# A change to a kernel

A Trainium2 kernel in raw Bass. Each change is traced through the code before it is run; then its result is given, and at the end why.

## The inputs

From the reference program:

~~~python
kernel_name = 'mk_decoder_postln_d4_seqx_r8_c3b6ec'
~~~

The reference program's inputs, by name, type and shape:

~~~text
x: float32 [8, 128, 256]
ctx_1024: float32 [8, 128, 128]
fside_BxSx2_0: float32 [8, 128, 2]
mask_BxS2_bf1: bool [8, 128]
L0_attn_Win: float32 [12320, 256]
L0_attn_Wout: float32 [256, 2048]
L0_attn_A_log: float32 [32]
L0_attn_dt_bias: float32 [32]
L0_attn_conv_w_x: float32 [32, 64, 4]
L0_attn_conv_w_b: float32 [32, 128, 4]
L0_attn_conv_w_c: float32 [32, 128, 4]
L0_xattn_Wq: float32 [256, 256]
L0_xattn_Wkv: float32 [128, 512]
L0_xattn_Wout: float32 [256, 256]
L0_xattn_bout: float32 [256]
L0_ffn_Wr: float32 [256, 8]
L0_ffn_br: float32 [8]
L0_ffn_Wd: float32 [8, 256, 16]
L0_ffn_bd: float32 [8, 16]
L0_ffn_Wu: float32 [8, 16, 256]
L0_ffn_bu: float32 [8, 256]
L1_attn_W_x: float32 [96, 256]
L1_attn_W_dt: float32 [256, 64]
L1_attn_b_dt: float32 [256]
L1_attn_A_log: float32 [256, 16]
L1_attn_D: float32 [256]
L1_xattn_Wq: float32 [256, 256]
L1_xattn_bq: float32 [256]
L1_xattn_Wk: float32 [128, 256]
L1_xattn_bk: float32 [256]
L1_xattn_Wv: float32 [128, 256]
L1_xattn_bv: float32 [256]
L1_xattn_Wkv_dca: float32 [128, 512]
L1_xattn_bkv_dca: float32 [512]
L1_xattn_qn_w: float32 [16]
L1_xattn_qn_b: float32 [16]
L1_xattn_kn_w: float32 [16]
L1_xattn_kn_b: float32 [16]
L1_xattn_kn_dca_w: float32 [16]
L1_xattn_kn_dca_b: float32 [16]
L1_xattn_Wo: float32 [256, 256]
L1_xattn_bo: float32 [256]
L1_ffn_w1: float32 [704, 256]
L1_ffn_w2: float32 [256, 704]
L1_ffn_w3: float32 [704, 256]
L2_attn_Wq: float32 [256, 256]
L2_attn_bq: float32 [256]
L2_attn_Wk: float32 [256, 256]
L2_attn_bk: float32 [256]
L2_attn_Wv: float32 [256, 256]
L2_attn_bv: float32 [256]
L2_attn_Wo: float32 [256, 256]
L2_attn_bo: float32 [256]
L2_xattn_Wq: float32 [256, 2048]
L2_xattn_Wk: float32 [128, 1024]
L2_xattn_Wv: float32 [128, 1024]
L2_xattn_Wo: float32 [2048, 256]
L2_ffn_weight: float32 [256, 256]
L2_ffn_scale: float32 [256]
L2_ffn_expert_masks: float32 [32, 256, 256]
L2_ffn_router_w: float32 [32, 256]
L3_attn_Wq: float32 [256, 256]
L3_attn_Wk: float32 [256, 256]
L3_attn_Wv: float32 [256, 256]
L3_attn_Wo: float32 [256, 256]
L3_xattn_Wq: float32 [256, 256]
L3_xattn_Wkv: float32 [128, 512]
L3_xattn_Wout: float32 [256, 256]
L3_xattn_bout: float32 [256]
L3_ffn_w_gate: float32 [704, 256]
L3_ffn_w_up: float32 [704, 256]
L3_ffn_w_down: float32 [256, 704]
L3_ffn_up_reorder_index: int32 [256]
L3_ffn_down_reorder_index: int32 [704]
~~~

## The kernel

This version passes the check below. Parts that the changes do not touch are left out, as marked.

~~~python
from collections import namedtuple
from contextlib import ExitStack
import numpy as np
import concourse.bass as bass
from concourse import mybir
F32 = mybir.dt.float32
F32R = mybir.dt.float32r
BF16 = mybir.dt.bfloat16
F16 = mybir.dt.float16
I32 = mybir.dt.int32
U16 = mybir.dt.uint16
ALU = mybir.AluOpType
ACT = mybir.ActivationFunctionType
AX = mybir.AxisListType
P = 128
B = 8
D = 256
DC = D // P
T = B * P
SSM_H = 32
DCA = 16
RANK, NS = 64, 16
HID = 704
# ... lines 24 to 28 left out
        self.sem = ctx.enter_context(nc.semaphore(name))
        self.base = 0
        self.here = 0
    def up(self, trips=1):
        self.here += trips
        return self.sem
    def at(self, n):
        return n + (self.base + CREDIT + 1)
    def close(self):
        self.base += self.here
        self.here = 0
class Chain:
    def __init__(self, nc, ctx, name):
        self.sem = ctx.enter_context(nc.semaphore(name))
        self.n = 0
        self.loop = None
    def then(self, eng, ins):
        self.n += 1
        ins.then_inc(self.sem, 1)
        eng.wait_ge(self.sem, self.n if self.loop is None else self.loop + self.n)
    def enter(self, i, per_trip):
        self.before, self.per_trip = self.n, per_trip
# ... lines 51 to 88 left out
SUBLAYERS = ["L0_attn", "L0_xattn", "L0_ffn", "L1_attn", "L1_xattn", "L1_ffn",
# ... lines 90 to 121 left out
        E, _, R = i[pre + "Wd"].shape
# ... lines 123 to 143 left out
    return np.concatenate([x, b, c], axis=1).transpose(0, 2, 1, 3)
def ssm_weights(w):
    n = SSM_H // 2
    wx, wz, wb, wc, _ = np.split(w, np.cumsum([SSM_H * 64, SSM_H * 64, SSM_H * P, SSM_H * P]))
# ... lines 148 to 158 left out
def constants():
# ... lines 160 to 164 left out
    angle = np.zeros((P, P), f)
    for q in range(2):
        angle[q] = np.where(c // 4 == q, freq[(c // 2) % 2], 0) * np.where(c % 2 == 0, -1, 1)
# ... lines 168 to 182 left out
def layout(parts):
    at, out = 0, {}
    for name, a in parts:
        out[name] = (at, a.shape[1])
        at += a.shape[1]
    return out, at
def joined(parts):
    return np.ascontiguousarray(np.concatenate([a if a.shape[0] == P else padded(a) for _, a in parts], axis=1))
ARENA = (4608, 10240)
# ... lines 192 to 198 stand in the diff
    "state_ready", "read_ready", "added", "mask_loaded0", "mask_loaded1", "mask_loaded2", "mask_loaded3",
    "expert_ready", "product_ready", "product_taken", "weights0", "weights1", "split_ready", "raw_ready", "tap_ready",
    "conv_ready", "conv_silu", "x_turned", "dtx_ready", "z_psum", "z_ready", "pair_ready", "decay_psum",
    "decays_ready", "cb_psum", "mixed_ready", "y_part", "y_copied", "square_ready", "gated_ready", "squares_summed",
# ... lines 203 to 206 left out
class Program:
    def __init__(self, nc, dram, layouts, out, ctx):
        self.nc, self.dram, self.layouts, self.out = nc, dram, layouts, out
        sb = lambda name, shape, dt=F32: ctx.enter_context(nc.sbuf_tensor(name, shape, dt))
        self.psum = ctx.enter_context(nc.psum_tensor("psum", [P, 8 * 512], F32))
        self.bank = [self.psum[:, n * 512:(n + 1) * 512] for n in range(8)]
        self.X = sb("X", [P, B, D])
        self.XT = sb("XT", [P, DC, T])
        self.ctxT = sb("ctxT", [P, T])
        self.arena = [sb(f"arena{n}", [P, ARENA[n]]) for n in range(2)]
        self.const = sb("const", [P, layouts["const"][1]])
        self.const16 = sb("const16", [P, 10 * P], BF16)
        self.cos = sb("cos", [P, T])
        self.sin = sb("sin", [P, T])
        self.tiny = sb("tiny", [P, 8])
        self.signals = {name: Signal(nc, ctx, name) for name in SIGNALS}
        self.s = namedtuple("Signals", SIGNALS)(*(self.signals[name] for name in SIGNALS))
        self.dve_chain = Chain(nc, ctx, "dve_chain")
        self.act_chain = Chain(nc, ctx, "act_chain")
        self.pool_chain = Chain(nc, ctx, "pool_chain")
        self.sub = 0
    def c(self, name):
        at, n = self.layouts["const"][0][name]
        return self.const[:, at:at + n]
    def c16(self, name):
        at, n = CONST16[name]
        return self.const16[:, at:at + n]
    def w(self, name):
        at, n = self.layouts[SUBLAYERS[self.sub]][0][name]
# ... lines 236 to 238 left out
    def close(self):
        for s in self.signals.values():
            s.close()
    def load_next(self, sync):
        nxt = self.sub + 1
        if nxt in self.subs and self.layouts[SUBLAYERS[nxt]][1]:
            n = self.layouts[SUBLAYERS[nxt]][1]
            sync.dma_start(self.arena[nxt % 2][:, :n], self.dram[SUBLAYERS[nxt]]).then_inc(
                self.s.weights_loaded.up(16), 16)
            self.weights_total = self.s.weights_loaded.at(self.s.weights_loaded.here - 1)
def prime(p, block):
    @block.sync
    def _(sync):
        for sig in p.signals.values():
# ... lines 253 to 272 stand in the diff
                cols = slice(q * P, (q + 1) * P)
# ... lines 274 to 286 stand in the diff
                if b % 2:
                    ins.then_inc(s.xT_psum.up(), 1)
        @block.scalar
        def _(act):
            for j in range(B // 2):
                act.wait_ge(s.xT_psum.sem, s.xT_psum.at(j))
                xT_out(nc.scalar.copy, p, j, p.bank[j])
    p.close()
# ... lines 295 to 300 stand in the diff
        sb = lambda name, shape, dt=F32: ctx.enter_context(nc.sbuf_tensor(f"{name}_{p.sub}", shape, dt))
        OT = sb("OT", [P, B, DC, P]) if O is not None else None
# ... lines 303 to 307 left out
        added = sb("added", [P, B, D]) if y is not None or O is not None else None
        J = B // 2
        src = p.X if added is None else added
        @block.sync
        def _(sync):
            if p.weights_total is not None:
                sync.wait_ge(s.weights_loaded.sem, p.weights_total)
            if last:
                for j in range(J):
                    sync.wait_ge(s.x_ready.sem, s.x_ready.at(j))
                    sync.wait_ge(s.x_odd_ready.sem, s.x_odd_ready.at(j))
                    sync.dma_start(p.out[:, 2 * j:2 * j + 2, :], p.X[:, 2 * j:2 * j + 2, :]).then_inc(s.stored.up(16), 16)
                sync.wait_ge(s.stored.sem, s.stored.at(s.stored.here - 1))
        @block.tensor
        def _(pe):
            def turn_O(j):
# ... lines 324 to 326 left out
                        ins = nc.tensor.transpose(bank[4 + j][:, k * P:(k + 1) * P], O[:, b, c * P:(c + 1) * P], p.c("ident"))
                ins.then_inc(s.oT_psum.up(), 1)
            def products(j):
                if O is not None:
                    pe.wait_ge(s.oT_ready.sem, s.oT_ready.at(j))
                if y is not None:
                    ins = y(j, bank)
                else:
                    wo = p.wc("wo", DC)
                    for b in (2 * j, 2 * j + 1):
                        for c in range(DC):
# ... lines 338 to 343 stand in the diff
                        k = b % 2 * DC + c
                        ins = nc.tensor.transpose(bank[4 + j][:, k * P:(k + 1) * P], p.X[:, b, c * P:(c + 1) * P], p.c("ident"))
                ins.then_inc(s.xT_psum.up(), 1)
            if O is not None:
# ... lines 348 to 357 left out
        def _(act):
            def O_out(j):
                act.wait_ge(s.oT_psum.sem, s.oT_psum.at(j))
                nc.scalar.copy(OT[:, 2 * j:2 * j + 2, :, :].rearrange("p b c t -> p (b c t)"), bank[4 + j][:, :]
                               ).then_inc(s.oT_ready.up(), 1)
# ... lines 363 to 366 left out
            for j in range(J + 2):
                if j < J:
                    if O is not None and j + 2 < J:
                        O_out(j + 2)
                    act.wait_ge(s.moments_ready.sem, s.moments_ready.at(j))
                    nc.scalar.activation(deviation[:, 2 * j:2 * j + 2], moments[:, 2 * j:2 * j + 2, 1], ACT.Sqrt, bias=p.tiny[:, 0:1]
                                         ).then_inc(s.deviation_ready.up(), 1)
                if 1 <= j <= J:
                    b = 2 * j - 1
                    act.wait_ge(s.shift_ready.sem, s.shift_ready.at(j - 1))
# ... lines 377 to 408 left out
        def _(pool):
            if bias is not None:
                both = bias.rearrange("p (o n) -> p o n", o=1).broadcast_to([P, 2, D])
                for j in range(J):
                    nc.gpsimd.tensor_tensor(p.X[:, 2 * j:2 * j + 2, :], p.X[:, 2 * j:2 * j + 2, :], both, ALU.add
                                            ).then_inc(s.bias_added.up(), 1)
# ... lines 415 to 420 left out
        for kind, _, eng in kinds:
# ... lines 422 to 433 left out
def project(p, QT, KT, V, rope, cross, scale, biased, heads):
    nc, s, bank = p.nc, p.s, p.bank
# ... lines 436 to 444 left out
    with ExitStack() as ctx, nc.Block(no_gpsimd_drain=True) as block:
        turned = ctx.enter_context(nc.sbuf_tensor(f"turned_{p.sub}", [P, 2, 512], F32))
# ... lines 447 to 451 left out
        def _(pool):
            nc.gpsimd.memset(by_head[:, :, :, 0, hd], 1.0)
            nc.gpsimd.memset(V[:, :, heads * (hd + 1):], 0.0)
        @block.sync
        def _(sync):
            p.load_next(sync)
# ... lines 458 to 475 left out
        def _(act):
            for n, name, k in tiles.of("act"):
                act.wait_ge(s.tile_ready.sem, s.tile_ready.at(n))
                if name == "wv":
                    ins = nc.scalar.copy(values(k), of_head(bank[n % 8][:, :]))
                else:
                    dst = (QT if name == "wq" else KT)[:, k[0], k[1] * 512:(k[1] + 1) * 512]
                    ins = nc.scalar.mul(dst, bank[n % 8][:, :], scale if name == "wq" else 1.0)
                ins.then_inc(s.tile_out_act.up(), 1)
# ... lines 485 to 510 left out
def attend(p, QT, KT, V, O, heads, causal=False, parts=((0, P),), beside=None):
    nc, s, bank = p.nc, p.s, p.bank
# ... lines 513 to 522 left out
    with ExitStack() as ctx, nc.Block(no_gpsimd_drain=True) as block:
        sb = lambda name, shape, dt=F32: ctx.enter_context(nc.sbuf_tensor(f"{name}_{p.sub}", shape, dt))
# ... lines 525 to 535 left out
        half = sb("half", [P, 2, D]) if np_ == 2 else None
# ... lines 537 to 540 left out
        turned = scores[0].bitcast(BF16)[:, 0:P]
        group = lambda r: slice(32 * r, 32 * r + 32)
        @block.sync
        def _(sync):
            sync.dma_start(pick_bits[:, :], p.dram["pick"][:, (np_ - 1) * 4 * P:np_ * 4 * P]).then_inc(s.loaded.up(16), 16)
# ... lines 546 to 562 left out
        def _(pe):
# ... lines 564 to 580 left out
                    ins = nc.tensor.matmul(score_bank(r)[:, :], p.c16("ident"), p.c16("after_row"), start=False, stop=True)
# ... lines 582 to 584 left out
                nc.tensor.transpose(turned, pieces[:, u % 2, :], p.c16("ident")).then_inc(s.limitsT_psum.up(), 1)
# ... lines 586 to 597 left out
                        nc.tensor.matmul(exponents[r][:, :], p.c16("ident"), p.c16("before_row"), start=False, stop=False)
            def limit(u):
                pe.wait_ge(s.limitsT_ready.sem, s.limitsT_ready.at(u))
                for slot in range(4):
                    cols = slice(slot * P, (slot + 1) * P)
# ... lines 603 to 621 left out
            def turn_read(u):
# ... lines 623 to 625 left out
                for k in range(np_):
                    for slot in range(4):
# ... lines 628 to 634 stand in the diff
                if here:
                    turn_limits(u)
# ... lines 637 to 679 left out
        def _(dve):
# ... lines 681 to 706 left out
            for u in range(U + 4):
# ... lines 708 to 713 left out
                if u < U:
# ... lines 715 to 718 left out
                    limit = limits[:, u % 2, :, :, :].rearrange("p r h k -> p r (h k)")
                    then(nc.vector.tensor_copy(piece[:, :, :, 0], limit))
# ... lines 721 to 764 stand in the diff
    with ExitStack() as ctx:
        sb = lambda name, shape, dt=F32: ctx.enter_context(nc.sbuf_tensor(f"{name}_{p.sub}", shape, dt))
        QT, KT, V = sb("QT", [P, DC, T]), sb("KT", [P, DC, T]), sb("V", [P, B, D + heads + 32])
        O = sb("O", [P, B, D])
        project(p, QT, KT, V, rope, cross, float((D // heads) ** -0.5), biased, heads)
        attend(p, QT, KT, V, O, heads, causal)
        epilogue(p, O=O, bias=p.w("bo") if rope or biased else None, last=p.last)
def two_part_attention(p):
    nc, s, bank = p.nc, p.s, p.bank
    H, hd = 16, 16
    n_main = P - DCA
    with ExitStack() as ctx:
        sb = lambda name, shape, dt=F32: ctx.enter_context(nc.sbuf_tensor(f"{name}_{p.sub}", shape, dt))
        QT, KT, V = sb("QT", [P, DC, T]), sb("KT", [P, DC, T]), sb("V", [P, B, 2 * (D + H) + 32])
        O = sb("O", [P, B, D])
        ternary = p.ternary
        with ExitStack() as inner:
# ... lines 782 to 791 left out
            with nc.Block(no_gpsimd_drain=True) as block:
                @block.sync
                def _(sync):
                    p.load_next(sync)
# ... lines 796 to 807 left out
                def _(pe):
                    wq = p.wc("wq", DC)
                    for n, (kind, k) in enumerate(tiles):
# ... lines 811 to 814 left out
                        for b in ((k,) if kind == "v" else (2 * k, 2 * k + 1)):
                            t = slice(b * P, (b + 1) * P)
                            dst = bank[n % 8][:, b % 2 * D:(b % 2 + 1) * D]
# ... lines 818 to 828 left out
                def _(dve):
                    for n, (kind, k) in enumerate(tiles):
# ... lines 831 to 835 left out
                        else:
                            bias = p.w("b" + kind).rearrange("p (o n) -> p o n", o=1).broadcast_to([P, 2, D])
# ... lines 838 to 903 left out
                                ins = nc.tensor.transpose(bank[n][:, at * P:(at + 1) * P], raw[k][:, b, c * P:(c + 1) * P], p.c("ident"))
# ... lines 905 to 908 left out
def grouped_attention(p):
    nc, s, bank = p.nc, p.s, p.bank
    H, KV = 16, 8
# ... lines 912 to 914 left out
        sb = lambda name, shape, dt=F32: ctx.enter_context(nc.sbuf_tensor(name, shape, dt))
# ... lines 916 to 936 left out
        wo = p.wc("wo", H)
# ... lines 938 to 941 left out
        scale = float(P ** -0.5)
        with nc.Block(no_gpsimd_drain=True) as block:
            @block.sync
            def _(sync):
                sync.dma_start(mask_u8[:, :], p.dram["mask_columns"]).then_inc(s.loaded.up(16), 16)
                sync.dma_start(row_u8[:, :], p.dram["mask_row"]).then_inc(s.loaded.up(16), 16)
                sync.dma_start(values[:, :, :], p.dram["ctx_rows"]).then_inc(s.loaded.up(16), 16)
            @block.gpsimd
            def _(pool):
                pool.wait_ge(s.loaded.sem, s.loaded.at(47))
                p.pool_chain.then(pool, nc.gpsimd.tensor_copy(mask[:, :], mask_u8[:, :]))
                nc.gpsimd.tensor_scalar(neg_row[:, :], row_u8[:, :], 1.0, -NEG, ALU.subtract, ALU.mult).then_inc(s.masked_ready.up(), 1)
                nc.gpsimd.tensor_tensor(values[:, :, :], values[:, :, :], mask[:, :].rearrange("p (b o) -> p b o", o=1).broadcast_to([P, B, P]), ALU.mult
                                        ).then_inc(s.operands_ready.up(), 1)
# ... lines 956 to 974 left out
            def _(act):
                nc.scalar.copy(XT_hi[:, :, :], p.XT[:, :, :]).then_inc(s.x_ready.up(), 1)
                for j in range(H // 2):
                    act.wait_ge(s.tile_ready.sem, s.tile_ready.at(j))
                    nc.scalar.activation(M[:, 0, 2 * j:2 * j + 2, :, :].rearrange("p h c n -> p (h c n)"), bank[j][:, :], ACT.Copy, scale=scale
                                         ).then_inc(s.tile_out_act.up(), 1)
                for j in range(0, H // 2, 2):
                    act.wait_ge(s.tile_ready.sem, s.tile_ready.at(H // 2 + j))
                    nc.scalar.copy(onward[:, 2 * j:2 * j + 2, :].rearrange("p h n -> p (h n)"), bank[j][:, :])
# ... lines 984 to 996 left out
        with nc.Block(no_gpsimd_drain=True) as block:
            @block.sync
            def _(sync):
                p.load_next(sync)
                for n, (at, cols, _, _, _) in enumerate(fp8.jobs):
                    if n >= 2:
                        sync.wait_ge(s.wq_ready.sem, s.wq_ready.at(n - 2))
                    sync.dma_start(stage[:, n % 2, :cols], p.dram["L3_ffn"][:, at:at + cols]).then_inc(staged[n % 2].up(16), 16)
# ... lines 1005 to 1034 left out
                        ins = nc.tensor.transpose(psumT[n % 2][:, h * P:(h + 1) * P], probs[:, n % 2, h, :], p.c("ident"))
# ... lines 1036 to 1131 left out
        sb = lambda name, shape, dt=F32: ctx.enter_context(p.nc.sbuf_tensor(name, shape, dt))
        where = p.layouts["L3_ffn"][0]
        self.jobs, self.at, total = [], [], 0
        for which, name in enumerate(("gate", "up", "down")):
# ... lines 1136 to 1142 left out
        self.by = sb("row_by", [P, len(self.jobs)])
# ... lines 1144 to 1148 left out
    then = lambda ins: p.dve_chain.then(dve, ins)
# ... lines 1150 to 1157 left out
    then = lambda ins: p.dve_chain.then(dve, ins)
# ... lines 1159 to 1168 left out
        by = xby[:, rows_].rearrange("p (b o) -> p b o", o=1).broadcast_to([P, 4, D])
        v4 = v.rearrange("p (b n) -> p b n", b=4)
        then(nc.vector.tensor_tensor(v4, p.X[:, rows_, :], by, ALU.mult))
        dst = xq[:, rows_, :].rearrange("p b n -> p (b n)")
# ... lines 1173 to 1179 left out
        sb = lambda name, shape, dt=F32: ctx.enter_context(p.nc.sbuf_tensor(name, shape, dt))
# ... lines 1181 to 1183 left out
        self.sums, self.scale, self.inv = sb("abs_sums", [P, 3]), sb("weight_scale", [P, 3]), sb("weight_inv", [P, 3])
        sub = SUBLAYERS.index("L1_ffn")
# ... lines 1186 to 1193 left out
        then = lambda ins: self.p.dve_chain.then(dve, ins)
# ... lines 1195 to 1201 left out
    nc, s, bank = p.nc, p.s, p.bank
    jobs, top = p.fp8.jobs, p.fp8.top
    with ExitStack() as ctx, nc.Block(no_gpsimd_drain=True) as block:
        sb = lambda name, shape, dt=F32: ctx.enter_context(nc.sbuf_tensor(name, shape, dt))
# ... lines 1206 to 1212 left out
        def _(sync):
            sync.dma_start(index[:, :], p.dram["down_index"]).then_inc(s.loaded.up(16), 16)
# ... lines 1215 to 1218 left out
                nc.vector.tensor_scalar(diag[:K, n, :], p.c("ident")[:K, :], top[:K, n:n + 1], None, ALU.mult).then_inc(s.wq_ready.up(), 1)
# ... lines 1220 to 1233 left out
                    ins = nc.tensor.transpose(wide(n % 2)[:m, k * P:k * P + K], p.fp8.of(n)[:, k * P:k * P + m], p.c16("ident")[:K, :K])
# ... lines 1235 to 1259 left out
def gated_ffn(p, fp8):
    nc, s, bank = p.nc, p.s, p.bank
    with ExitStack() as ctx:
        sb = lambda name, shape, dt=F32: ctx.enter_context(nc.sbuf_tensor(f"{name}_{p.sub}", shape, dt))
# ... lines 1264 to 1273 left out
        up = sb("up", [P, 2, HID])
# ... lines 1275 to 1290 left out
                def _(sync):
                    p.load_next(sync)
                @block.vector
                def _(dve):
                    then_x(dve)
# ... lines 1296 to 1302 left out
        with nc.Block(no_gpsimd_drain=True) as block:
# ... lines 1304 to 1331 left out
                        ins = nc.tensor.transpose(hT_psum[:KH[c], c * P:(c + 1) * P], hq[:, n % 2, c * P:c * P + KH[c]], p.c16("ident"))
# ... lines 1333 to 1370 left out
            def _(dve):
# ... lines 1372 to 1405 left out
                def turned(n):
                    r = n % 2
                    dve.wait_ge(s.hqT_psum.sem, s.hqT_psum.at(n))
                    if n >= 2:
                        dve.wait_ge(s.y_ready.sem, s.y_ready.at(n - 2))
                    nc.vector.tensor_scalar(hqT[:, r, :HC - 1, :].rearrange("p c t -> p (c t)"), hT_psum[:, :(HC - 1) * P], -128.0, None, ALU.max)
                    nc.vector.tensor_scalar(hqT[:KH[-1], r, HC - 1, :], hT_psum[:KH[-1], (HC - 1) * P:HC * P], -128.0, None, ALU.max
                                            ).then_inc(s.hqT_ready.up(), 1)
# ... lines 1414 to 1434 left out
def state_space(p):
    nc, s, bank = p.nc, p.s, p.bank
    PAIRS, TILES, TAPS = SSM_H // 2, 5, 4
    weights_here = (s.weights0, s.weights1)
    with ExitStack() as ctx:
        sb = lambda name, shape, dt=F32: ctx.enter_context(nc.sbuf_tensor("ssm_" + name, shape, dt))
        gated = sb("gated", [P, PAIRS, T])
        at = p.layouts[SUBLAYERS[p.sub + 1]][1]
# ... lines 1443 to 1450 left out
        with ExitStack() as inner:
# ... lines 1452 to 1462 left out
            late = spare(T)
# ... lines 1464 to 1476 left out
            with ExitStack() as first, nc.Block(no_gpsimd_drain=True) as block:
                z_split = [[first.enter_context(nc.sbuf_tensor(f"ssm_z{r}{k}", [P, T], F32R)) for k in range(2)] for r in range(2)]
# ... lines 1479 to 1490 stand in the diff
                    for g in range(4):
# ... lines 1492 to 1502 left out
                def _(pe):
                    def project_z(g, b):
# ... lines 1505 to 1507 left out
                        if n == 0:
                            pe.wait_ge(s.x_ready.sem, s.x_ready.at(1))
# ... lines 1510 to 1512 left out
                        for kw, kx, c in products:
                            ins = nc.tensor.matmul(z_bank(n)[:, :], (XT_hi, XT_lo)[kx][:, c, b * P:(b + 1) * P],
# ... lines 1515 to 1520 stand in the diff
                                                   p.wc("w_dt", DC)[:, c, :], start=(c == 0), stop=(c == DC - 1))
                    ins.then_inc(s.tile_ready.up(), 1)
# ... lines 1523 to 1528 left out
                    ins.then_inc(s.tile_ready.up(), 1)
                    for n in range(16, 32):
                        project_z(n // 8, n % 8)
# ... lines 1532 to 1537 stand in the diff
                    act.wait_ge(s.ln_ready.sem, s.ln_ready.at(0))
                    nc.scalar.activation(u[:, :, :], u[:, :, :], ACT.Exp).then_inc(s.exp_ready.up(), 1)
# ... lines 1540 to 1544 left out
                @block.vector
                def _(dve):
# ... lines 1547 to 1552 stand in the diff
                    nc.vector.scalar_tensor_tensor(u[:, :, :], raw_dt[:, :, :], -1.0, raw_dt[:, :, :], ALU.mult, ALU.min
                                                   ).then_inc(s.ln_ready.up(), 1)
# ... lines 1555 to 1563 left out
                    dve.wait_ge(s.tile_ready.sem, s.tile_ready.at(1))
# ... lines 1565 to 1587 left out
            with nc.Block(no_gpsimd_drain=True) as block:
                @block.sync
                def _(sync):
                    def load(m, r, has_a, has_b, has_next, trips):
                        for half in range(2) if has_a else ():
# ... lines 1593 to 1597 left out
                            src = p.dram["ssm_in"][bass.ds(m, 1), half, :, :, :n].rearrange("o p c n -> (o p) c n")
# ... lines 1599 to 1601 left out
                def _(pool):
# ... lines 1603 to 1616 left out
                    def step(m, r, has_a, has_b, has_next, trips):
# ... lines 1618 to 1628 left out
                        if has_b:
                            pool.wait_ge(s.y_copied.sem, s.y_copied.at(m + -1))
                            here = gated[:, bass.ds(m + -1, 1), :].rearrange("p o n -> p (o n)")
# ... lines 1632 to 1658 left out
                            nc.tensor.matmul(to[:, :], p.c16("ident"), p.c16("before_row"), start=True, stop=False)
# ... lines 1660 to 1683 left out
                                ins = nc.tensor.transpose(bank[6 + half][:, b % 4 * P:(b % 4 + 1) * P], xs[:, b * P:(b + 1) * P], p.c("ident"))
# ... lines 1685 to 1721 left out
                def _(act):
                    def step(m, r, has_a, has_b, has_next, trips):
# ... lines 1724 to 1728 left out
                        def silu(m, r, tile):
# ... lines 1730 to 1732 left out
                            dst = xs[:, :] if tile == 0 else bc[r][tile - 1][:, :]
# ... lines 1734 to 1825 left out
            p.close()
        scaled = sb("scaled", [P, 2, T])
        scaledT = [sb(f"scaledT{k}", [P, 2, B, P], F32R) for k in range(2)]
        wo_part = [sb(f"wo{k}", [P, 2, D], F32R) for k in range(2)]
# ... lines 1830 to 1840 stand in the diff
                    p.pool_chain.then(pool, nc.gpsimd.tensor_tensor(halves(wo_part[0][:, n % 2, :]), halves(wo[:, n, :]), two, ALU.mult))
                    nc.gpsimd.tensor_tensor(wo_part[1][:, n % 2, :], wo[:, n, :], wo_part[0][:, n % 2, :].bitcast(F32), ALU.subtract
                                            ).then_inc(s.split_ready.up(), 1)
            @block.vector
            def _(dve):
                then = lambda ins: p.dve_chain.then(dve, ins)
                nc.vector.memset(zeros[:, :], 0.0).then_inc(s.added.up(), 1)
                nc.vector.tensor_scalar(squares[:, :, :], squares[:, :, :], 1.0 / 64, 1e-6, ALU.mult, ALU.add
                                        ).then_inc(s.moments_ready.up(), 1)
                dve.wait_ge(s.deviation_ready.sem, s.deviation_ready.at(0))
                then(nc.vector.reciprocal(squares[:, :, :], squares[:, :, :]))
                def scale(n):
                    if n >= 2:
                        dve.wait_ge(s.oT_psum.sem, s.oT_psum.at(n - 2))
# ... lines 1855 to 1862 stand in the diff
                    if n >= 2:
                        dve.wait_ge(s.pv_done.sem, s.pv_done.at(n - 2))
                    nc.vector.tensor_tensor(scaledT[1][:, n % 2, :, :].rearrange("p b t -> p (b t)"), turned(n),
                                            scaledT[0][:, n % 2, :, :].rearrange("p b t -> p (b t)").bitcast(F32), ALU.subtract
# ... lines 1867 to 1872 stand in the diff
                    for c in range(DC):
                        at = b % 2 * D + c * P
                        nc.tensor.matmul(bank[b // 2][:, at:at + P], p.XT[:, c, b * P:(b + 1) * P], p.c("ident"), start=(at == 0), stop=False)
                def turn(n):
# ... lines 1877 to 1879 left out
                    for b in range(B):
# ... lines 1881 to 1886 stand in the diff
                    pe.wait_ge(s.split_ready.sem, s.split_ready.at(n))
# ... lines 1888 to 1893 left out
                pe.wait_ge(s.added.sem, s.added.at(0))
                for j in range(B // 2):
                    ins = nc.tensor.matmul(bank[j][:, :], p.c16("ident"), zeros[:, :], start=False, stop=True)
                ins.then_inc(s.y_ready.up(), 1)
            @block.scalar
            def _(act):
                act.wait_ge(s.moments_ready.sem, s.moments_ready.at(0))
                nc.scalar.activation(squares[:, :, :], squares[:, :, :], ACT.Sqrt).then_inc(s.deviation_ready.up(), 1)
                for n in range(PAIRS):
                    act.wait_ge(s.oT_psum.sem, s.oT_psum.at(n))
# ... lines 1904 to 1909 stand in the diff
        epilogue(p, last=p.last)
def low_rank_experts(p):
    nc, s, bank = p.nc, p.s, p.bank
    E, R, K = 8, 16, 2
    BONUS = 3.0 * (1.0 - 1 / 625)
    with ExitStack() as ctx:
        sb = lambda name, shape, dt=F32: ctx.enter_context(nc.sbuf_tensor(name, shape, dt))
# ... lines 1917 to 1929 left out
        with nc.Block(no_gpsimd_drain=True) as block:
            @block.gpsimd
            def _(pool):
                nc.gpsimd.memset(spaced[:, :, :, :], 0.0).then_inc(s.operands_ready.up(), 1)
            @block.sync
            def _(sync):
                p.load_next(sync)
# ... lines 1937 to 1955 left out
                    ins = nc.tensor.transpose(bank[5 + b // 4][:, b % 4 * P:(b % 4 + 1) * P], h[:, b, :], p.c("ident"))
                ins.then_inc(s.hT_psum.up(), 1)
            @block.scalar
            def _(act):
                act.wait_ge(s.dt_ready.sem, s.dt_ready.at(0))
                nc.scalar.activation(gates[:, :, :], logits[:, :, :], ACT.Exp).then_inc(s.exp_ready.up(), 1)
                act.wait_ge(s.hT_psum.sem, s.hT_psum.at(0))
                nc.scalar.copy(gatesT[:, :, :].rearrange("p h t -> p (h t)"), bank[3][:, :2 * P])
                act.wait_ge(s.hT_psum.sem, s.hT_psum.at(1))
                nc.scalar.copy(hT[:, :, :].rearrange("p b t -> p (b t)"), p.psum[:, 5 * 512:7 * 512])
# ... lines 1966 to 2017 left out
    nc, s, bank = p.nc, p.s, p.bank
# ... lines 2019 to 2021 left out
        sb = lambda name, shape, dt=F32: ctx.enter_context(nc.sbuf_tensor(name, shape, dt))
# ... lines 2023 to 2030 left out
        with ExitStack() as inner, nc.Block(no_gpsimd_drain=True) as block:
# ... lines 2032 to 2039 left out
            def _(sync):
                p.load_next(sync)
            @block.tensor
            def _(pe):
                for b in range(B):
                    for c in range(DC):
                        ins = nc.tensor.matmul(bank[0][:, b * E:(b + 1) * E], p.XT[:, c, b * P:(b + 1) * P], router[:, c, :],
                                               start=(c == 0), stop=(c == DC - 1))
                ins.then_inc(s.tile_ready.up(), 1)
            @block.scalar
            def _(act):
                act.wait_ge(s.dt_ready.sem, s.dt_ready.at(0))
                nc.scalar.activation(probs[:, :, :], logits[:, :, :], ACT.Exp).then_inc(s.exp_ready.up(), 1)
# ... lines 2053 to 2080 left out
            def _(sync):
                with sync.Fori(0, trips) as i:
                    for r in range(4):
                        sync.wait_ge(s.expert_ready.sem, s.expert_ready.at(i * 4 + (r - 4)))
                        sync.dma_start(mask[:, r, :], p.dram["expert_masks"][bass.ds(i * 4 + r, 1), :, :, :].rearrange(
                            "o p c n -> (o p) (c n)")).then_inc(mask_loaded[r].up(16 * trips), 16)
# ... lines 2087 to 2111 left out
            def _(dve):
                with dve.Fori(0, trips) as i:
                    for r in range(4):
                        e = i * 4 + r
                        for b in range(B):
                            dve.wait_ge(s.product_ready.sem, s.product_ready.at(e * B + b))
                            dve.wait_ge(s.product_taken.sem, s.product_taken.at(e * B + (b - B)))
                            nc.vector.scalar_tensor_tensor(acc[:, b, :], bank[b][:, :D], gate[:, r % 2, b:b + 1], acc[:, b, :],
                                                           ALU.mult, ALU.add).then_inc(s.product_taken.up(trips), 1)
# ... lines 2121 to 2123 left out
            def _(dve):
                scale = p.w("scale").rearrange("p (o n) -> p o n", o=1).broadcast_to([P, B, D])
                p.dve_chain.then(dve, nc.vector.tensor_tensor(acc[:, :, :], acc[:, :, :], scale, ALU.mult))
                nc.vector.tensor_tensor(p.X[:, :, :], p.X[:, :, :], acc[:, :, :], ALU.add)
        p.close()
        epilogue(p, last=p.last)
def selective_scan(p):
    nc, s, bank = p.nc, p.s, p.bank
    with ExitStack() as ctx:
# ... lines 2133 to 2156 left out
            def _(sync):
                p.load_next(sync)
# ... lines 2159 to 2180 left out
            def _(pool):
                for k, v in enumerate([a for a, _ in quadratics] + [offset]):
                    ins = nc.gpsimd.memset(shifts[:, k:k + 1], v)
                ins.then_inc(s.terms_ready.up(), 1)
                nc.gpsimd.tensor_copy(selector[:, :, :], p.c("third")[:96, :2 * NS].rearrange("p (n o) -> p n o", o=1).broadcast_to([96, 2 * NS, P])
                                      )
                nc.gpsimd.tensor_tensor(read[:, 0, :, :], p.XT[:, :, :], p.w("d").rearrange("p (c o) -> p c o", o=1).broadcast_to([P, DC, T]),
                                        ALU.mult).then_inc(s.selector_ready.up(), 1)
# ... lines 2189 to 2251 left out
            def _(pool):
                with pool.Fori(0, trips) as i:
                    for r in range(2):
                        n = i * 2 + r
                        for c in range(DC):
                            if c == 0:
                                pool.wait_ge(s.b_ready.sem, s.b_ready.at(n))
                            pool.wait_ge(s.state_ready.sem, s.state_ready.at(n * 2 + (c - 2)))
                            nc.gpsimd.tensor_tensor(fed[:, c, :], dtx[:, c, :], b_all[:, r, :], ALU.mult).then_inc(s.input_ready.up(trips), 1)
# ... lines 2261 to 2326 left out
        with nc.Block(no_gpsimd_drain=True) as block:
            @block.tensor
            def _(pe):
                for b in range(B):
                    for c in range(DC):
                        k = b % 2 * DC + c
                        ins = nc.tensor.transpose(bank[b // 2][:, k * P:(k + 1) * P], xy[:, c, b * P:(b + 1) * P], p.c("ident"))
                    if b % 2:
                        ins.then_inc(s.xT_psum.up(), 1)
            @block.scalar
            def _(act):
                for j in range(B // 2):
                    act.wait_ge(s.xT_psum.sem, s.xT_psum.at(j))
                    nc.scalar.copy(p.X[:, 2 * j:2 * j + 2, :].rearrange("p b n -> p (b n)"), bank[j][:, :])
# ... lines 2341 to 2361 left out
def build(nc, dram, layouts, out, subs):
    with ExitStack() as ctx:
        p = Program(nc, dram, layouts, out, ctx)
        p.subs, p.sub, p.weights_total = subs, subs[0], None
# ... lines 2366 to 2377 stand in the diff
            if SUBLAYERS[sub] == "L2_xattn":
                p.fp8 = QuantisedWeights(p, ctx)
            p.last = sub == subs[-1]
            name = SUBLAYERS[sub]
# ... lines 2382 to 2392 left out
def kernel(**inputs):
# ... lines 2394 to 2398 left out
    layouts = {name: layout(parts) for name, parts in packs.items()}
# ... lines 2400 to 2405 left out
    dram = {name: nc.dram_tensor(f"in_{name}", a.shape, mybir.dt.from_np(a.dtype), kind="ExternalInput").ap()
# ... lines 2407 to 2411 left out
~~~

## The check

Each version is built for the chip and then run in the instruction-level simulator with its race detector on. The run must end, and the outputs must be finite and agree with the reference within bounds. A version can fail by a data race, a semaphore race, a deadlock, NaN or inf, wrong values, a read of memory that it has not written, or a refusal by the build. The simulator fills memory that was never written with NaN and refuses most reads of bytes that still belong to an earlier tile.

## Change 1, to the kernel above

~~~diff
--- before.py
+++ after.py
@@ -192,7 +192,7 @@
 SIGNALS = (
     "weights_loaded", "loaded", "tile_ready", "tile_out_act", "tile_out_dve", "scores_ready", "negmax_ready",
     "probs_ready", "probsT_psum", "probsT_ready", "pv_done", "operands_ready", "out_ready", "y_ready",
-    "moments_ready", "deviation_ready", "bias_added", "relu_ready", "terms_ready", "term_product", "factor_ready", "shift_ready", "x_odd_ready", "x_ready", "xT_psum", "oT_psum", "oT_ready", "stored",
+    "moments_ready", "deviation_ready", "bias_added", "angle_ready", "const_loaded", "wo_loaded", "relu_ready", "terms_ready", "term_product", "factor_ready", "shift_ready", "x_odd_ready", "x_ready", "xT_psum", "oT_psum", "oT_ready", "stored",
     "scaled_ready", "xqT_psum", "xqT_ready", "gu_ready", "gu_taken", "gate_scaled", "silu_ready", "hq_ready",
     "hqT_psum", "hqT_ready", "gates_ready", "exp_ready", "h_ready", "hT_psum", "dt_ready", "ln_ready",
     "selector_ready", "bc_out", "centred", "squared", "b_spread", "c_spread", "b_ready", "decay_ready", "input_ready",
@@ -253,20 +253,22 @@
             sync.sem_inc(sig.sem, CREDIT)
 def load_inputs(p, x, const):
     nc, s = p.nc, p.s
+    late = sum(p.layouts[SUBLAYERS[0]][0]["wo"])
     with nc.Block(no_gpsimd_drain=True) as block:
         @block.sync
         def _(sync):
-            for dst, src in ((p.X[:, :, :], x), (p.const[:, :], const)):
-                sync.dma_start(dst, src).then_inc(s.loaded.up(16), 16)
-            n = p.layouts[SUBLAYERS[p.sub]][1]
-            if n:
-                sync.dma_start(p.arena[p.sub % 2][:, :n], p.dram[SUBLAYERS[p.sub]]).then_inc(s.loaded.up(16), 16)
-            sync.wait_ge(s.loaded.sem, s.loaded.at(s.loaded.here - 1))
+            sync.dma_start(p.const[:, :], const).then_inc(s.const_loaded.up(16), 16)
+            for half in range(2):
+                four = slice(4 * half, 4 * half + 4)
+                sync.dma_start(p.X[:, four, :], x[:, four, :]).then_inc(s.loaded.up(16), 16)
+            n = p.layouts[SUBLAYERS[0]][1]
+            sync.dma_start(p.arena[0][:, late:n], p.dram[SUBLAYERS[0]][:, late:n]).then_inc(s.weights_loaded.up(16), 16)
+            p.weights_total = s.weights_loaded.at(15)
         @block.vector
         def _(dve):
             for n, v in enumerate((1e-5, 1e-6, np.pi / 2)):
                 nc.vector.memset(p.tiny[:, n:n + 1], float(v))
-            dve.wait_ge(s.loaded.sem, s.loaded.at(s.loaded.here - 1))
+            dve.wait_ge(s.const_loaded.sem, s.const_loaded.at(15))
             nc.vector.tensor_copy(p.c16("ident"), p.c("ident"))
             nc.vector.tensor_copy(p.c16("ones"), p.c("ones"))
             for q in range(4):
@@ -274,13 +276,12 @@
                 p.dve_chain.then(dve, nc.vector.tensor_tensor(p.c16("after_row")[:, cols], p.c("up_to"), p.c("ident"), ALU.subtract))
                 nc.vector.tensor_scalar(p.c16("after_row")[:, cols], p.c16("after_row")[:, cols], NEG, None, ALU.mult)
                 nc.vector.tensor_scalar(p.c16("before_row")[:, cols], p.c("up_to"), -NEG, NEG, ALU.mult, ALU.add)
-    p.close()
-def transpose_x(p):
-    nc, s = p.nc, p.s
-    with nc.Block(no_gpsimd_drain=True) as block:
         @block.tensor
         def _(pe):
+            pe.wait_ge(s.const_loaded.sem, s.const_loaded.at(15))
             for b in range(B):
+                if b % 4 == 0:
+                    pe.wait_ge(s.loaded.sem, s.loaded.at(b * 4 + 15))
                 for c in range(DC):
                     ins = nc.tensor.transpose(p.bank[b // 2][:, (b % 2 * DC + c) * P:(b % 2 * DC + c + 1) * P],
                                               p.X[:, b, c * P:(c + 1) * P], p.c("ident"))
@@ -295,6 +296,9 @@
 def xT_out(copy, p, j, bank):
     dst = p.XT[:, :, 2 * j * P:(2 * j + 2) * P].rearrange("p c (b t) -> p b c t", b=2)
     return copy(dst, bank[:, :].rearrange("p (b c t) -> p b c t", b=2, c=DC))
+def hold_clock(p, bank, times):
+    for _ in range(times):
+        p.nc.tensor.matmul(bank[:, :], p.c16("ident"), p.c16("after_row"), start=True, stop=True)
 def epilogue(p, O=None, y=None, bias=None, last=False):
     nc, s, bank = p.nc, p.s, p.bank
     with ExitStack() as ctx, nc.Block(no_gpsimd_drain=True) as block:
@@ -338,6 +342,8 @@
                             ins = nc.tensor.matmul(bank[j][:, b % 2 * D:(b % 2 + 1) * D], OT[:, b, c, :], wo[:, c, :], start=(c == 0), stop=(c == DC - 1))
                 ins.then_inc(s.y_ready.up(), 1)
             def turn_x(j):
+                if added is None:
+                    hold_clock(p, bank[0], (6, 3, 3, 2)[j])
                 for b, ready in ((2 * j, s.x_ready), (2 * j + 1, s.x_odd_ready)):
                     pe.wait_ge(ready.sem, ready.at(j))
                     for c in range(DC):
@@ -628,7 +634,10 @@
                         ins = nc.tensor.transpose(turned_bank(k)[:, slot * P:(slot + 1) * P], heads_read[:, u % 2, k, slot, :], p.c("ident"))
                 ins.then_inc(s.read_turned.up(), 1)
             for r in range(4):
+                if r % 2 == 0:
+                    hold_clock(p, bank[7], (6, 0, 4)[r])
                 score(0, r)
+            hold_clock(p, bank[7], 7)
             pe.wait_ge(s.loaded.sem, s.loaded.at(15))
             for u in range(U + 2):
                 more, here = u + 1 < U, u < U
@@ -721,44 +730,6 @@
                     nc.vector.tensor_tensor(piece[:, :, :, 1], limit, piece[:, :, :, 0], ALU.subtract).then_inc(s.limits_ready.up(), 1)
                     if beside is not None:
                         beside(dve, u)
-    p.close()
-def rope_tables(p, pos, ctxT):
-    nc, s, bank = p.nc, p.s, p.bank
-    with ExitStack() as ctx, nc.Block(no_gpsimd_drain=True) as block:
-        sb = lambda name, shape, dt=F32: ctx.enter_context(nc.sbuf_tensor(name, shape, dt))
-        position = sb("position", [2, T])
-        turns = sb("turns", [P, T])
-        angle = sb("angle", [P, T])
-        @block.sync
-        def _(sync):
-            sync.dma_start(position[:, :], pos).then_inc(s.loaded.up(16), 16)
-            sync.dma_start(p.ctxT[:, :], ctxT).then_inc(s.weights_loaded.up(16), 16)
-            sync.wait_ge(s.weights_loaded.sem, s.weights_loaded.at(15))
-        @block.tensor
-        def _(pe):
-            pe.wait_ge(s.loaded.sem, s.loaded.at(15))
-            for half in range(2):
-                ins = nc.tensor.matmul(bank[half][:, :], p.c("angle")[0:2, :], position[:, half * 512:(half + 1) * 512],
-                                       start=True, stop=True)
-            ins.then_inc(s.tile_ready.up(), 1)
-        @block.vector
-        def _(dve):
-            then = lambda ins: p.dve_chain.then(dve, ins)
-            dve.wait_ge(s.tile_ready.sem, s.tile_ready.at(0))
-            for half in range(2):
-                cols = slice(half * 512, (half + 1) * 512)
-                then(nc.vector.tensor_scalar(turns[:, cols], bank[half][:, :], float(1 / (2 * np.pi)), 12582912.0, ALU.mult, ALU.add))
-                then(nc.vector.tensor_scalar(turns[:, cols], turns[:, cols], -12582912.0, None, ALU.add))
-                then(nc.vector.scalar_tensor_tensor(angle[:, cols], turns[:, cols], -6.28125, bank[half][:, :], ALU.mult, ALU.add))
-                then(nc.vector.scalar_tensor_tensor(angle[:, cols], turns[:, cols], float(6.28125 - 2 * np.pi), angle[:, cols], ALU.mult, ALU.add))
-                then(nc.vector.tensor_scalar(angle[:, cols], angle[:, cols], -3.1415925, 3.1415925, ALU.max, ALU.min))
-                ins = nc.vector.scalar_tensor_tensor(turns[:, cols], angle[:, cols], -1.0, angle[:, cols], ALU.mult, ALU.max)
-            ins.then_inc(s.x_ready.up(), 1)
-        @block.scalar
-        def _(act):
-            act.wait_ge(s.x_ready.sem, s.x_ready.at(0))
-            nc.scalar.activation(p.sin[:, :], angle[:, :], ACT.Sin)
-            nc.scalar.activation(p.cos[:, :], turns[:, :], ACT.Sin, bias=p.tiny[:, 2:3], scale=-1.0)
     p.close()
 def attention_sublayer(p, heads, rope=False, cross=False, biased=False, causal=False):
     nc = p.nc
@@ -1479,12 +1450,16 @@
                 row = lambda t: t.rearrange("p (o n) -> p o n", o=1).broadcast_to([P, B, SSM_H])
                 z_raw = [gated[:, 12 + g, :] for g in range(4)]
                 z_bank = lambda n: bank[4 + n % 4]
+                weights_now = p.weights_total
                 @block.sync
                 def _(sync):
                     for g in range(4):
                         landed = s.loaded if g == 0 else s.weights0
                         sync.dma_start(z_raw[g].rearrange("p (c n) -> p c n", c=DC), p.dram["ssm_z"][g]).then_inc(landed.up(16), 16)
+                    n = PAIRS * D
+                    sync.dma_start(p.arena[0][:, :n], p.dram[SUBLAYERS[0]][:, :n]).then_inc(s.wo_loaded.up(16), 16)
                     p.load_next(sync)
+                wo_total = s.wo_loaded.at(15)
                 @block.gpsimd
                 def _(pool):
                     ones8 = p.c("ones").rearrange("p (o n) -> p o n", o=1).broadcast_to([P, 8, P])
@@ -1515,6 +1490,7 @@
                                                    z_split[g % 2][kw][:, :].rearrange("p (c n) -> p c n", c=DC)[:, c, :],
                                                    start=(kw, kx, c) == products[0], stop=(kw, kx, c) == products[-1])
                         ins.then_inc(s.z_psum.up(), 1)
+                    pe.wait_ge(s.weights_loaded.sem, weights_now)
                     for b in range(B):
                         for c in range(DC):
                             ins = nc.tensor.matmul(bank[0][:, b * SSM_H:(b + 1) * SSM_H], p.XT[:, c, b * P:(b + 1) * P],
@@ -1532,6 +1508,7 @@
                 @block.scalar
                 def _(act):
                     nc.scalar.copy(XT_hi[:, :, :], p.XT[:, :, :]).then_inc(s.x_ready.up(), 1)
+                    act.wait_ge(s.weights_loaded.sem, weights_now)
                     nc.scalar.activation(a[:, :], p.w("a_log"), ACT.Exp).then_inc(s.exp_ready.up(), 1)
                     act.wait_ge(s.loaded.sem, s.loaded.at(15))
                     nc.scalar.copy(z_split[0][0][:, :], z_raw[0]).then_inc(s.hq_ready.up(), 1)
@@ -1547,6 +1524,7 @@
                     then = lambda ins: p.dve_chain.then(dve, ins)
                     dve.wait_ge(s.x_ready.sem, s.x_ready.at(0))
                     nc.vector.tensor_tensor(XT_lo[:, :, :], p.XT[:, :, :], XT_hi[:, :, :].bitcast(F32), ALU.subtract).then_inc(s.x_ready.up(), 1)
+                    dve.wait_ge(s.weights_loaded.sem, weights_now)
                     dve.wait_ge(s.tile_ready.sem, s.tile_ready.at(0))
                     then(nc.vector.tensor_tensor(raw_dt[:, :, :], bank[0][:, :B * SSM_H].rearrange("p (b h) -> p b h", b=B),
                                                  row(p.w("dt_bias")), ALU.add))
@@ -1830,11 +1808,20 @@
         zeros = sb("zeros", [P, 512], BF16)
         wo = p.wc("wo", PAIRS)
         turned = lambda n: p.psum[:, (4 + 2 * (n % 2)) * 512:(6 + 2 * (n % 2)) * 512]
+        position = sb("position", [2, T])
+        turns = sb("turns", [P, T])
+        angle = sb("angle", [P, T])
         with nc.Block(no_gpsimd_drain=True) as block:
+            @block.sync
+            def _(sync):
+                sync.dma_start(position[:, :], p.dram["pos"]).then_inc(s.loaded.up(16), 16)
+                sync.dma_start(p.ctxT[:, :], p.dram["ctxT"]).then_inc(s.const_loaded.up(16), 16)
+                sync.wait_ge(s.const_loaded.sem, s.const_loaded.at(15))
             @block.gpsimd
             def _(pool):
                 two = p.c("ones").rearrange("p (o n) -> p o n", o=1).broadcast_to([P, 2, P])
                 halves = lambda a: a.rearrange("p (o n) -> p o n", o=2)
+                pool.wait_ge(s.wo_loaded.sem, wo_total)
                 for n in range(PAIRS):
                     if n >= 2:
                         pool.wait_ge(s.pv_done.sem, s.pv_done.at(n - 2))
@@ -1855,8 +1842,24 @@
                     nc.vector.tensor_tensor(
                         scaled[:, n % 2, :].rearrange("p (k n) -> p k n", n=64), gated[:, n, :].rearrange("p (k n) -> p k n", n=64),
                         squares[:, n, :].rearrange("p (k o) -> p k o", o=1).broadcast_to([P, 2 * B, 64]), ALU.mult).then_inc(s.scaled_ready.up(), 1)
+                def turning(n):
+                    if n == 4:
+                        then(nc.vector.tensor_scalar(turns[:, :], angle[:, :], float(1 / (2 * np.pi)), 12582912.0, ALU.mult, ALU.add))
+                    if n == 5:
+                        then(nc.vector.tensor_scalar(turns[:, :], turns[:, :], -12582912.0, None, ALU.add))
+                    if n == 6:
+                        then(nc.vector.scalar_tensor_tensor(angle[:, :], turns[:, :], -6.28125, angle[:, :], ALU.mult, ALU.add))
+                    if n == 7:
+                        then(nc.vector.scalar_tensor_tensor(angle[:, :], turns[:, :], float(6.28125 - 2 * np.pi), angle[:, :], ALU.mult, ALU.add))
+                    if n == 8:
+                        then(nc.vector.tensor_scalar(angle[:, :], angle[:, :], -3.1415925, 3.1415925, ALU.max, ALU.min))
+                    if n == 9:
+                        nc.vector.scalar_tensor_tensor(turns[:, :], angle[:, :], -1.0, angle[:, :], ALU.mult, ALU.max
+                                                       ).then_inc(s.angle_ready.up(), 1)
                 dve.wait_ge(s.gated_ready.sem, s.gated_ready.at(-1))
                 scale(0)
+                dve.wait_ge(s.tile_ready.sem, s.tile_ready.at(0))
+                then(nc.vector.tensor_copy(angle[:, :], turned(1)))
                 scale(1)
                 for n in range(PAIRS):
                     dve.wait_ge(s.oT_ready.sem, s.oT_ready.at(n))
@@ -1867,6 +1870,7 @@
                                             ).then_inc(s.hqT_ready.up(), 1)
                     if n + 2 < PAIRS:
                         scale(n + 2)
+                    turning(n)
             @block.tensor
             def _(pe):
                 for b in range(B):
@@ -1881,6 +1885,11 @@
                         ins = nc.tensor.transpose(turned(n)[:, b * P:(b + 1) * P], scaled[:, n % 2, b * P:(b + 1) * P], p.c("ident"))
                     ins.then_inc(s.oT_psum.up(), 1)
                 turn(0)
+                pe.wait_ge(s.loaded.sem, s.loaded.at(15))
+                for half in range(2):
+                    ins = nc.tensor.matmul(turned(1)[:, half * 512:(half + 1) * 512], p.c("angle")[0:2, :], position[:, half * 512:(half + 1) * 512],
+                                           start=True, stop=True)
+                ins.then_inc(s.tile_ready.up(), 1)
                 for n in range(PAIRS):
                     if n + 1 < PAIRS:
                         turn(n + 1)
@@ -1904,6 +1913,9 @@
                     if n >= 2:
                         act.wait_ge(s.pv_done.sem, s.pv_done.at(n - 2))
                     nc.scalar.copy(scaledT[0][:, n % 2, :, :].rearrange("p b t -> p (b t)"), turned(n)).then_inc(s.oT_ready.up(), 1)
+                act.wait_ge(s.angle_ready.sem, s.angle_ready.at(0))
+                nc.scalar.activation(p.sin[:, :], angle[:, :], ACT.Sin)
+                nc.scalar.activation(p.cos[:, :], turns[:, :], ACT.Sin, bias=p.tiny[:, 2:3], scale=-1.0)
                 act.wait_ge(s.y_ready.sem, s.y_ready.at(0))
                 nc.scalar.copy(p.X[:, :, :].rearrange("p b n -> p (b n)"), p.psum[:, 0:4 * 512])
         p.close()
@@ -2366,12 +2378,10 @@
         with nc.Block(no_gpsimd_drain=True) as block:
             prime(p, block)
         load_inputs(p, dram["x"], dram["const"])
-        transpose_x(p)
         for sub in subs:
-            if sub == max(1, subs[0]):
-                rope_tables(p, dram["pos"], dram["ctxT"])
             p.sub = sub
-            p.weights_total = None
+            if sub:
+                p.weights_total = None
             if SUBLAYERS[sub] == "L1_xattn":
                 kept = ctx.enter_context(ExitStack())
                 p.ternary = TernaryWeights(p, kept)
~~~

### Trace

1. Hunks in order.
 - SIGNALS gains `angle_ready`, `const_loaded`, `wo_loaded`.
 - `load_inputs` now loads const on `const_loaded`, X in two halves on `loaded`, and `arena[0][:, late:n]` on `weights_loaded`. The final sync wait goes, and the transposes of `transpose_x` (banks 0..3) join this block.
 - `hold_clock` is new. It is used in `epilogue.turn_x` on bank 0 and in `attend` on bank 7.
 - `rope_tables` is removed.
 - The first SSM block loads wo columns on `wo_loaded` and adds three waits for `weights_now`.
 - The last SSM block gains `position`, `turns`, `angle`, the ctxT load, an angle matmul into banks 6 and 7, DVE steps `turning(n)` and two Sin activations.
 - `build` drops the two calls and keeps `weights_total` for sub 0.

2. Are the new signals primed? `prime` walks `p.signals.values()` and adds CREDIT to each, and `at(n)` gives base + CREDIT + 1 + n. `const_loaded.at(15)` is therefore CREDIT+16, exactly one DMA. Each name is in SIGNALS. The const wait has one DMA behind it and is sound.

3. X halves. Sync issues `sync.dma_start(p.X[:, four, :], x[:, four, :]).then_inc(s.loaded.up(16), 16)` for half 0 and at once for half 1. No wait stands between them. PE at b=0 waits `s.loaded.at(15)`, value CREDIT+16, and at b=4 waits `at(31)`, value CREDIT+32. The total of 32 is right, so the second wait proves both halves. Does the first wait prove half 0? Page "DMA: Bandwidth & Descriptors" of the Trainium skill says each of up to 16 engines adds its own +1 when its share lands, and that two in-flight DMAs on one semaphore can fill the count before the first has landed. For example, 15 increments of half 0 plus one of half 1 reach CREDIT+16 while one engine's partitions of half 0 are still unwritten. Sharing the SP queue does not order completion. PE would then transpose `p.X[:, 0, ...]` too soon. Nothing printed closes this: `const_loaded` covers const only. The wait at 16 can be met by different increments.

4. First weights load. `load_inputs` issues arena columns `late:n` on `weights_loaded`, with `p.weights_total = s.weights_loaded.at(15)` = CREDIT+16, and sync no longer waits for it. `p.close()` moves the base by 16, but the total stays absolute. In the SSM block, `weights_now` is captured before `load_next`. `load_next` then issues `arena[1]` with another `s.weights_loaded.up(16)`, with no sync wait on the first load. PE, ACT and DVE wait for CREDIT+16. Early engine completions of the arena[1] load can therefore help satisfy that wait. The z and wo DMAs issued in between, four of the former and one of the latter, do not form a wait. This is the same pattern as in step 3, with `w_dt`, `a_log` and `dt_bias` at stake, though far longer in time.

5. Who reads const and tiny in the merged block? DVE waits `const_loaded` before ident, and PE waits it before its first transpose. ACT waits `xT_psum.at(j)`, which incremented transposes supply. The tiny memsets are used in later blocks. X is complete before the block ends because PE passes the wait at 31.

6. The wo part. `late = sum(layout["wo"])` is offset plus width. If wo stands first, it is 16*256 = 4096 and matches `n = PAIRS * D`. The order of that pack is in left-out lines. The pool waits `wo_total` before reading `wo[:, n, :]`, and only that DMA increments `wo_loaded` in the printed lines. That read is ordered.

7. `hold_clock` in the epilogue. `added is None` means O and y are both None, so no product uses banks 0..3, while `turn_x` writes banks 4..7. Does the ACT copy of banks 0..3 into X still run? It belongs to the previous block. `after_row` is [P, 512], since four P-wide slices are written in `load_inputs`, so one matmul fills one bank, both operands are BF16 and the output is FP32. Counts (6,3,3,2) cover j = 0..3.

8. `hold_clock` in attend. r = 0 gives 6, r = 2 gives 4, and the tuple index never exceeds 2. After the scores, 7 more matmuls run. Whether a score bank is bank 7 lies in left-out lines. PE completes matmuls in issue order, so a later start=True on bank 7 follows them. No printed line puts a reader there this early.

9. Angle matmul in the last SSM block. `turned(1)` is banks 6 and 7. PE runs `turn(0)` in banks 4 and 5, waits `loaded.at(15)` (one DMA in this block), writes banks 6 and 7, and increments `tile_ready`. DVE runs `scale(0)`, waits `tile_ready.at(0)`, copies to `angle` under the chain, then runs `scale(1)`. PE's `turn(1)` needs `scaled` slot 1, and its wait is in left-out lines. With a wait on `scaled_ready`, the copy is finished first. No cycle shows: `scale(0)` has no wait on PE, and `turn(0)` needs only `scale(0)`.

10. DVE steps: n=4 forms turns, n=5 subtracts the constant, n=6 and n=7 correct angle, n=8 clamps, and n=9 writes abs into turns and increments `angle_ready`. Each earlier one is chained, so the read-after-write hazard is met. The loop has 16 trips, so all run. ACT waits `angle_ready.at(0)` after its own loop, and the Sin inputs stay within pi. The formula is the one of the removed block. ctxT is waited on by sync at its own signal before the block ends.

11. Space: the new tiles cost 12 KiB per partition. Gated is 64 KiB, arenas 58, scaled 8, scaledT 16, wo_part 4, X, XT, ctxT, cos and sin 28. That is about 190 KiB with the new tiles, plus const, const16 and small tiles. The hidden layouts prevent a full sum, but no overflow is shown.

12. Weighing: rope arithmetic, signal totals and `hold_clock` show no printed fault. Two intermediate waits, `loaded.at(15)` and `weights_now`, each have two outstanding DMAs behind one semaphore. The first met is `loaded.at(15)` at b=0. A semaphore race is the expected report; the doubt is whether the detector treats two DMAs of one queue as ordered, which would let the version pass.

Verdict before the run: it fails with a semaphore race (chance of passing: 40 in 100).

### Result

The version failed with a semaphore race.

~~~text
SemaphoreRace: PE (I-204) waits for semaphore $101 loaded >= 32, which can be met by SP (I-173) (incremented it to 32) and also by SP (I-174) (incremented it to 48): on hardware the wait may pass after either.
~~~

## Trying a fix

Step 3 found it: PE's wait `loaded >= 32` counts SP's I-173, while I-174 raises the same semaphore to 48. A repair needs a semaphore per X half; idle `stored` serves the second. Step 4's pair on `weights_loaded` needs `load_next` held behind the first load.

~~~diff
--- before.py
+++ after.py
@@ -259,7 +259,7 @@
         def _(sync):
             sync.dma_start(p.const[:, :], const).then_inc(s.const_loaded.up(16), 16)
-            for half in range(2):
+            for half, landed in enumerate((s.loaded, s.stored)):
                 four = slice(4 * half, 4 * half + 4)
-                sync.dma_start(p.X[:, four, :], x[:, four, :]).then_inc(s.loaded.up(16), 16)
+                sync.dma_start(p.X[:, four, :], x[:, four, :]).then_inc(landed.up(16), 16)
             n = p.layouts[SUBLAYERS[0]][1]
             sync.dma_start(p.arena[0][:, late:n], p.dram[SUBLAYERS[0]][:, late:n]).then_inc(s.weights_loaded.up(16), 16)
@@ -282,5 +282,6 @@
             for b in range(B):
                 if b % 4 == 0:
-                    pe.wait_ge(s.loaded.sem, s.loaded.at(b * 4 + 15))
+                    landed = (s.loaded, s.stored)[b // 4]
+                    pe.wait_ge(landed.sem, landed.at(15))
                 for c in range(DC):
                     ins = nc.tensor.transpose(p.bank[b // 2][:, (b % 2 * DC + c) * P:(b % 2 * DC + c + 1) * P],
@@ -1459,4 +1460,5 @@
                     n = PAIRS * D
                     sync.dma_start(p.arena[0][:, :n], p.dram[SUBLAYERS[0]][:, :n]).then_inc(s.wo_loaded.up(16), 16)
+                    sync.wait_ge(s.weights_loaded.sem, weights_now)
                     p.load_next(sync)
                 wo_total = s.wo_loaded.at(15)
~~~

Each X wait now has one DMA behind it, and the next increment of `weights_loaded` is ordered after the increments that `weights_now` counts. `close()` carries the 16 added to `stored` into its base, so the final stores keep their counts. The new sync wait depends only on a DMA already issued, so it adds no deadlock. What remains is what left-out lines may hide: whether bank 7 holds live scores during `hold_clock`, the pack order behind `late`, and the space total. Chance of passing: 77 in 100.

The patched version failed with a data race.

~~~text
RaceCondition: Single-core race (core 0)
WRITE(ctxT) without proper synchronization with prior op READ(ctxT) which is Pool instruction #220, but this WRITE is only synchronized with Pool instructions through #219. The current op is SDMA packets on HWDGE queue of SP (qSPDynamicHW) engines 0,1,2,3,4,5,6,7,8,9,10,11,12,13,14,15 (#43 on engine 0).
Prior Instruction I-978 :  PL TensorTensor wait:S[y_copied]>=32 out=[dt.float32@ssm_gated_set+15360:[[16384, 128], [1, 1024]]] in=[dt.float32@ctxT_set:[[1024, 128], [1, 1024]], dt.float32@ssm_gated_set+15360:[[16384, 128], [1, 1024]]] op=AluOpType.mult  update:S[gated_ready]++1
[cut]
~~~

### A second try, on top of the first

The run shows the semaphore race gone and another fault that it hid. The message, cut at its end, pairs an SP DMA that writes `ctxT` with Pool I-978 (#220), which still reads `ctxT` into the last 1024 columns of `ssm_gated` and then increments `gated_ready`; SP is synchronized with Pool only through #219. `ctxT` thus serves as scratch in the pair loop. Change 1 moved its load from `rope_tables` into the last SSM block, whose `_(sync)` waits for nothing, and the preceding block is built with `no_gpsimd_drain=True`. DVE guards itself there with `s.gated_ready.at(-1)`; SP has no such wait. A repair has to put that wait before the loads; ahead of `position` it also covers any freed bytes under that tile.

~~~diff
--- before.py
+++ after.py
@@ -1817,4 +1817,5 @@
             @block.sync
             def _(sync):
+                sync.wait_ge(s.gated_ready.sem, s.gated_ready.at(-1))
                 sync.dma_start(position[:, :], p.dram["pos"]).then_inc(s.loaded.up(16), 16)
                 sync.dma_start(p.ctxT[:, :], p.dram["ctxT"]).then_inc(s.const_loaded.up(16), 16)
~~~

After `p.close()`, `at(-1)` is the full count of the pair loop, the value DVE already waits for, so I-978 has finished before SP writes `ctxT`. No cycle arises: Pool owes SP nothing there, and `turn(0)` likely needs the same count through `scale(0)`. The writes to `sin` and `cos` follow DVE's wait through `angle_ready`. Later blocks of the change were possibly not reached, above all `hold_clock` on bank 7 and its left-out score banks. Chance of passing: 77 in 100.

The patched version passed the check.

The passing run confirms that the second fault was ordering between Pool and `ctxT`; the patched version was not run on a chip. It cures the faults. No run tested the `weights_now` hunk alone. The first try says that the repair "needs" one semaphore per X half and `load_next` held back. Each pair could take either remedy, a semaphore of its own or a later load that waits for the first. The second try puts the wait before both loads, but the reported fault needs it only before the `ctxT` load. That hunk gives up overlap of the two weight loads, and `position`, not named in the message, now waits too. The second cause says `_(sync)` "waits for nothing"; it waits for `const_loaded`, but after issuing the `ctxT` load.

## Why change 1 failed

The first deciding rule is on the DMA page of the Trainium skill: a 128-partition DMA runs on 16 engines, each posting its increment when its own share has landed, and nothing orders two DMAs of one queue across engines, so one engine may post for both while another has not finished the first. Before the change, `load_inputs` waited only for `s.loaded.here - 1`, the sum of all loads, which needs every increment. The same page reports stale partitions from this pattern on trn2, so a chip could transpose stale X. This kernel was not run on a chip.

The second rule: a DMA may overwrite a buffer only after its last reader has finished, and SP's program order says nothing about Pool. Before the change, `rope_tables` loaded `ctxT` after the last SSM block and the epilogue. In that SSM block DVE had already waited for the full `gated_ready`, so Pool's last read was finished.

The trace in hindsight. The verdict before the run was right, and step 3 decided it: two loads in flight, a wait at the first total, and the 15 + 1 arithmetic all hold.

Step 10 is right that sync waits for the `ctxT` load: `const_loaded` also served the const load, but `close()` has put those 16 increments into the base. The step looked only at the load's completion, not at who still reads `ctxT` when the load starts; step 12 therefore missed the second fault.

The result settles the doubt in step 12 whether the detector "treats two DMAs of one queue as ordered": for the increments of these two loads on one semaphore it does not. Step 4's race on `weights_loaded` is the same pattern, but no run reported it: the first run stopped earlier, and the patched version holds `load_next` behind the first load. Steps 6, 8, 9 and 11 rested partly on left-out lines.

To carry over. When one wait for several DMAs on a semaphore is split into waits at partial totals, check that no later DMA on that semaphore can be in flight at an earlier wait, unless it was issued after a wait for the increments which that earlier wait counts. If one can, give each in-flight load its own semaphore, let the later load wait for the earlier one, or keep one wait for the sum of all loads. When a load moves to an earlier block, also find the last accesses to its destination and, where no wait orders the load after them already, make the issuing engine wait for them.
